# A change to a kernel

A Trainium2 kernel in Tile. Each change is traced through the code before it is run; then its result is given, and at the end why.

## The inputs

From the reference program:

~~~python
kernel_name = 'mk_recurrent_d2_jaxref_r4_2f8faf'
~~~

The reference program's inputs, by name, type and shape:

~~~text
L0_attn_x: float32 [2, 2048, 256]
L0_attn_qkv_w: float32 [256, 768]
L0_attn_qkv_b: float32 [768]
L0_attn_rq_w: float32 [256, 64]
L0_attn_rq_b: float32 [64]
L0_attn_rkv_w: float32 [256, 128]
L0_attn_rkv_b: float32 [128]
L0_attn_rout_w: float32 [64, 256]
L0_attn_rout_b: float32 [256]
L0_attn_out_w: float32 [256, 256]
L0_attn_out_b: float32 [256]
L0_attn_gl_w: float32 [16, 1]
L0_attn_gr_w: float32 [16, 1]
L0_ffn_Wr: float32 [8, 256]
L0_ffn_W1: float32 [8, 256, 1024]
L0_ffn_b1: float32 [8, 1024]
L0_ffn_Wo: float32 [1024, 256]
L0_ffn_bo: float32 [256]
L0_ffn_gamma: float32 [256]
L0_ffn_beta: float32 [256]
L1_attn_ln1_g: float32 [256]
L1_attn_ln1_b: float32 [256]
L1_attn_w_qkv: float32 [256, 768]
L1_attn_b_qkv: float32 [768]
L1_attn_w_out: float32 [256, 256]
L1_attn_b_out: float32 [256]
L1_attn_ln2_g: float32 [256]
L1_attn_ln2_b: float32 [256]
L1_attn_w1: float32 [256, 1024]
L1_attn_b1: float32 [1024]
L1_attn_w2: float32 [1024, 256]
L1_attn_b2: float32 [256]
L1_ffn_wqkv: float32 [2, 256, 1536]
L1_ffn_q_scale: float32 [2, 64]
L1_ffn_k_scale: float32 [2, 64]
L1_ffn_wo: float32 [2, 512, 256]
L1_ffn_ln_g: float32 [2, 256]
L1_ffn_ln_b: float32 [2, 256]
L1_ffn_w1: float32 [2, 256, 1364]
L1_ffn_b1: float32 [2, 1364]
L1_ffn_w2: float32 [2, 682, 256]
L1_ffn_b2: float32 [2, 256]
~~~

## The kernel

This version passes the check below. Parts that the changes do not touch are left out, as marked.

~~~python
from contextlib import ExitStack
import concourse.bass as bass
import concourse.tile as tile
from concourse import mybir
from concourse._compat import with_exitstack
F32 = mybir.dt.float32
AF = mybir.ActivationFunctionType
ALU = mybir.AluOpType
AX = mybir.AxisListType
P = 128
B, S, D = 2, 2048, 256
NT = B * S // P
TPB = S // P
GT = 4
GW = GT * P
NG = NT // GT
GPB = NG // B
E, FF = 8, 1024
I32 = mybir.dt.int32
FT = NT + E - 1
# ... lines 21 to 25 left out
def kernel_body(ctx: ExitStack, tc: tile.TileContext, io: dict, col: dict):
# ... lines 27 to 29 left out
    def sb(pool, shape, tag, bufs=None):
# ... lines 31 to 51 left out
    ati = const.tile([P, NT], I32, name="ati", tag="ati")
# ... lines 53 to 64 left out
    def ln_rsqrt(rs, mv, eps):
        n = mv.shape[1]
        nc.gpsimd.tensor_scalar(rs, mv[:, :, 1], eps, 1.0, ALU.add, ALU.mult)
        nc.gpsimd.tensor_tensor(rs, rs, nhalf[:, 0:n], ALU.pow)
    def normalize(out, in_, mv, rs, i):
        nc.vector.tensor_scalar(out, in_, mv[:, i, 0:1], rs[:, i : i + 1], ALU.subtract, ALU.mult)
    def in_turn(*lanes):
        order = []
        for i, (a, b, lane) in enumerate(lanes):
            total, at = sum(w for w, _ in lane), 0.0
            for w, do in lane:
                order.append((a + (b - a) * (at + w / 2) / total, i, len(order), do))
                at += w
        for _, _, _, do in sorted(order, key=lambda x: x[:3]):
            do()
    def soften(pr, sc, mask, mn):
        nc.vector.tensor_tensor_reduce(pr, sc, mask, 1.0, CAP, ALU.add, ALU.min, mn)
    def weigh16(pool, q, kT, bi, nk, mask, zs, blk, more=None):
        banks = [bank("s") for _ in range(4)]
# ... lines 84 to 139 left out
    def sums():
        return [bank("acc").rearrange("p (b q) -> p b q", q=P) for _ in range(2)]
# ... lines 142 to 146 left out
    def divided(pool, aT, rz):
# ... lines 148 to 152 left out
        for e in range(2):
            h = slice(64 * e, 64 * e + 64)
            nc.vector.tensor_tensor(
# ... lines 156 to 158 left out
                ALU.mult,
            )
        return o
    def project_q(hT, w, q, bq, c):
        mm = bank("s")
# ... lines 164 to 166 left out
        be, bo = bq
        nc.scalar.activation(q[:, :, 0, :], m3, AF.Identity, bias=be[:, c : c + 1], scale=cc("even"))
        nc.vector.tensor_scalar(q[:, :, 1, :], m3, cc("odd"), bo[:, c : c + 1], ALU.mult, ALU.add)
    def project_k(hT, w, kT, bk, c):
        mm = bank("s")
# ... lines 172 to 180 left out
        mm = bank("s")[:, 0 : 2 * P].rearrange("p (b n) -> p b n", b=2)
# ... lines 182 to 194 left out
    def masked_biases(pool, name):
        be = sb(pool, [P, 2], "bqe", 1)
        bo = sb(pool, [P, 2], "bqo", 1)
        b = cols[:, col[name] : col[name] + 2]
        nc.vector.tensor_scalar(be, b, cc("even"), None, ALU.mult)
        nc.vector.tensor_scalar(bo, b, cc("odd"), None, ALU.mult)
# ... lines 201 to 209 left out
        mm = bank("s")[:, 0:D]
# ... lines 211 to 229 left out
    stream = sb(res, [P, NT * D], "stream")
    G = stream.rearrange("p (n d) -> p n d", d=D)
# ... lines 232 to 237 left out
    def rotation_rows(rw, row):
        w = row.rearrange("p (a h d) -> p a h d", a=2, h=2)
        nc.vector.tensor_copy(rw[:, 0:2, :, :], w)
        nc.vector.tensor_scalar(rw[:, 2:4, 0, :], w[:, :, 1, :], -1.0, None, ALU.mult)
# ... lines 242 to 250 left out
    def group(r):
        return slice((r % NG) * GT, (r % NG) * GT + GT)
# ... lines 253 to 258 left out
    def shift(pool, what, r, x, t0=0, nt=GT):
        xs, h = shifted_rows(pool, what, r), x[:, :, P:D]
        b = t0 + nt
        c = min(b, GT - 1)
        nc.sync.dma_start(xs[1:113, t0:b, :], h[0:112, t0:b, :])
        nc.sync.dma_start(xs[113:128, t0:b, :], h[112:127, t0:b, :])
        if t0 < c:
            nc.sync.dma_start(xs[0:1, t0 + 1 : c + 1, :], h[127:128, t0:c, :])
        if b == GT and r % GPB < GPB - 1:
            nc.sync.dma_start(shifted_rows(pool, what, r + 1)[0:1, 0, :], h[127:128, GT - 1, :])
    def gate_head(r):
        x = G[:, group(r), :]
        lane = []
        if r < NG:
# ... lines 273 to 285 left out
            def product(t):
                nc.gpsimd.tensor_tensor(d["sg"][:, t, :], d["sg"][:, t, :], d["yg"][:, t, :], ALU.mult)
# ... lines 288 to 323 left out
    def gate_branch(next_head):
        NR, NM = 2 * NG, 2 * NT
# ... lines 326 to 353 left out
        def weigh64(qT, kT, blk, nk):
            banks = [bank("s") for _ in range(2)]
# ... lines 356 to 394 left out
        x1s, tiles, scores, turns, accs, outs = {}, {}, {}, {}, {}, {}
# ... lines 396 to 414 left out
        def prepare(m):
            l, r, t = m // NT, m // GT, m % GT
            d = tiles[m] = {}
            def begin():
# ... lines 419 to 421 left out
                nc.gpsimd.tensor_tensor(tab, bc(b, 2, [P, 4, 2, 32]), rw[l], ALU.mult)
# ... lines 423 to 452 left out
            def cross(hf):
                if not hf:
                    d["r2"] = sb(pools["scr"], [P, 2, 8, DH], "scr", 5)
                nc.gpsimd.tensor_tensor(
# ... lines 457 to 459 left out
                    ALU.mult,
# ... lines 461 to 468 left out
            def straight():
                nc.vector.tensor_tensor(
# ... lines 471 to 473 left out
                    ALU.mult,
# ... lines 475 to 477 left out
            def scale():
                nc.vector.tensor_tensor(d["sq"], d["sq"], bc(d["inv"], 3, [P, 2, 8, DH]), ALU.mult)
# ... lines 480 to 499 left out
        def sum_block(i):
            n, blk = i // 2, i % 2
            if not blk:
                accs[n] = [
                    bank("acc")[:, 0 : 4 * (DH + 1)].rearrange("p (b u d) -> p b u d", b=2, u=2) for _ in range(2)
# ... lines 505 to 507 left out
        def divide(n):
# ... lines 509 to 514 left out
            for w in range(2):
                nc.vector.tensor_tensor(
                    o[:, :, :, w, :], acc[w][:, :, :, 0:DH], bc(rz[:, w, :, :], 3, [P, 2, 2, DH]), ALU.mult
# ... lines 518 to 534 left out
        def project_tile(n):
# ... lines 536 to 538 left out
            for c in range(4):
                nc.tensor.matmul(
                    mm[:, 0:D],
                    lhsT=oT[:, c // 2, c % 2, :, :].rearrange("p b q -> p (b q)"),
                    rhs=wo[n // NT][:, c, :],
# ... lines 544 to 548 left out
            nc.vector.tensor_tensor(x1s[r][:, t, :], mm[:, 0:D], G[:, n % NT, :], ALU.add)
            if n == NT - 1:
# ... lines 551 to 553 left out
        def finish(n):
            return [(0.5, lambda: divide(n)), (0.5, lambda: turn_out(n)), (1, lambda: project_tile(n))]
        def attention(r):
            lane = []
            for i in range(2 * GT * r, 2 * GT * (r + 1)):
                n, odd = i // 2 - 1, i % 2
                def small(i=i, odd=odd):
                    if i + 1 < 2 * NM:
                        score(i + 1)
                    sum_block(i)
                    if odd and i + 1 < 2 * NM:
                        divide(i // 2)
                lane += [(1, lambda i=i: turn_weights(i)), (1, lambda: None), (1.5, small)]
# ... lines 567 to 571 left out
        def forward(r, t0=0, nt=GT):
            d = {}
            l, g = r // NG, r % NG
            ts, w = range(t0, t0 + nt), nt * P
            def begin():
                d["x1"] = x1s[r]
                shift(pe, "xs_b", r, d["x1"], t0, nt)
                d["mv"] = sb(pe, [P, GT, 2], "f_mv", 2)
                d["rs"] = sb(pe, [P, GT], "f_rs", 2)
                d["h2"] = sb(pe, [P, GT, P], "h2", 1)
# ... lines 582 to 584 left out
            def norm(t):
                xs = shifted["xs_b", r]
                normalize(d["h2"][:, t, :], d["x1"][:, t, 0:P], d["mv"], d["rs"], t)
                normalize(xs[:, t, :], xs[:, t, :], d["mv"], d["rs"], t)
            def turn(c):
                tp = bank("tp")
                for i, t in enumerate(ts):
                    nc.tensor.transpose(
                        tp[:, i * P : (i + 1) * P], shifted["xs_b", r][:, t, :] if c else d["h2"][:, t, :], ident
# ... lines 594 to 597 left out
                else:
                    nc.vector.tensor_scalar(out, tp[:, 0:w], cc(f"d_lg{l}", c), cc(f"d_lb{l}", c), ALU.mult, ALU.add)
            def widen(cs):
# ... lines 601 to 610 left out
                for c in cs:
# ... lines 612 to 618 left out
                    nc.vector.scalar_tensor_tensor(
                        d["u"][0:n, c, 0:w], linear, cc(f"d_b1a{l}", c, n), ge[0:n], ALU.add, ALU.mult
                    )
            def narrow(t):
                x1, i = d["x1"][:, t, :], t - t0
# ... lines 624 to 633 left out
                nc.vector.tensor_tensor(G[:, g * GT + t, :], mm[:, 0:D], x1, ALU.add)
            lane = [(0.1, begin), (3, lambda: None)]
            lane += [(0.7, lambda t=t: moments(t)) for t in ts]
            lane += [(1, lambda: ln_rsqrt(d["rs"][:, t0 : t0 + nt], d["mv"][:, t0 : t0 + nt, :], 1e-5))]
            lane += [(0.5, lambda: None)]
            lane += [(0.7, lambda t=t: norm(t)) for t in ts]
            lane += [(0.7, lambda c=c: turn(c)) for c in range(2)] + [(0.5, lambda: None)]
            lane += [(3.4, lambda c=c: widen(range(c, c + 2))) for c in range(0, HC, 2)]
            if r % NG == NG - 1:
                lane.append((0, (lambda: load_w1(1)) if r < NG else load_c_w1))
            lane += [(2.6, lambda t=t: narrow(t)) for t in ts]
            if l:
                gg = G[:, g * GT + t0 : g * GT + t0 + nt, :]
                lane.append((0.5, lambda: nc.scalar.activation(gg, gg, AF.Silu)))
            if r % NG == NG - 1:
                lane.append((0, (lambda: load_w2(1)) if r < NG else load_c_w2))
# ... lines 650 to 653 left out
        lanes = []
        for r in range(NR):
            lanes.append((r, r + 1, attention(r)))
            ahead = [prepare(m) for m in range(GT * r + 2, min(GT * r + GT + 2, NM))]
            if r == NG - 1:
                ahead.insert(2, [(0, lambda: load_wqkv(1)), (4, lambda: rotation_rows(rw[1], row1)), (4, lambda: None)])
# ... lines 660 to 662 left out
            lanes.append((r, r + (1 if r < NR - 1 else 0.5), sum(ahead, [])))
            if r < NR - 1:
                head = next_head if not r else gate_head(r + 1)
                lanes.append((r - 0.2 if r and r + 1 < NG else r, r + (0.45 if r else 0.35), head))
            if r < NR - 2:
                lanes.append((r + 1.25, r + 2.65, forward(r)) if r < NR - 3 else (r + 1.25, r + 2.35, forward(r)))
        return [prepare(m) for m in range(2)], begin, lanes, forward(NR - 2), [step for _, step in finish(NM - 1)], forward(NR - 1)
    ctx.enter_context(tc.manual_schedule(engines=ordered))
    with ExitStack() as l0_ctx:
        def pool(name, bufs, side, ctx=l0_ctx):
# ... lines 673 to 676 left out
        oh = sb(l0, [P, NT, E], "oh")
# ... lines 678 to 683 left out
        cst_r = sb(ph, [P, GT, D], "sg", 1).rearrange("p t d -> p (t d)")[:, 0 : 2 * (NT * E + E)]
# ... lines 685 to 689 left out
        for g in range(NG):
            xn.append(sb(xp, [P, GT, D], "xn", NG))
# ... lines 692 to 711 left out
        before = cst_a[:, 520:648]
        starts = cst_a[:, 648 : 648 + NT]
        places = cst_a[:, 648 + NT : 648 + NT + 64]
        along, number = (cst_a[:, 648 + NT + 64 + a :][:, 0:n] for a, n in ((0, P), (P, NT)))
# ... lines 716 to 719 left out
        nc.vector.tensor_scalar(brq[:, 0:1], cc("a_brq"), cc("even"), None, ALU.mult)
        nc.vector.tensor_scalar(brq[:, 1:2], cc("a_brq"), cc("odd"), None, ALU.mult)
        logits = [bank("acc") for _ in range(2)]
        def prep(g):
# ... lines 724 to 731 left out
            def scales():
                ln_rsqrt(d["rs"], d["mv"], 1e-5)
                nc.gpsimd.tensor_tensor(d["off"], d["mv"][:, :, 0], d["rs"], ALU.mult)
                nc.gpsimd.tensor_scalar(d["off"], d["off"], -1.0, 0.0, ALU.mult, ALU.add)
# ... lines 736 to 764 left out
        def choose(half):
            ts = slice(half * NT // 2, (half + 1) * NT // 2)
            o, shape = oh[:, ts, :], [P, NT // 2, E]
            lg = logits[half].rearrange("p (t n) -> p t n", n=32)[:, :, 0:E]
            mx = sb(l0, [P, NT // 2], "mx", 2)
            nc.vector.tensor_reduce(mx, lg, AX.X, ALU.max)
            nc.vector.tensor_tensor(o, lg, bc(mx, 2, shape), ALU.is_equal)
            nc.vector.tensor_tensor(o, o, bc(desc, 1, shape), ALU.mult)
# ... lines 773 to 775 left out
        def route():
# ... lines 777 to 791 left out
            def ranks():
                mm = bank("s")
                n = NT * E
# ... lines 795 to 801 left out
                d["rank"] = sb(xr, [P, NT, E], "rank")
# ... lines 803 to 805 left out
            def ends():
                need = sb(xr, [P, E, NT], "need")
                nc.vector.tensor_tensor(need, bc(d["total"], 2, [P, E, NT]), bc(starts, 1, [P, E, NT]), ALU.is_gt)
                ends = [sb(xr, [P, E], f"ends{i}") for i in range(2)]
                nc.vector.tensor_reduce(ends[0], need, AX.X, ALU.add)
                tiles = sb(xr, [P, E], "tiles")
                nc.vector.tensor_copy(tiles, ends[0])
                k, b = 1, 0
                while k < E:
                    nc.vector.tensor_copy(ends[1 - b][:, 0:k], ends[b][:, 0:k])
                    nc.vector.tensor_tensor(ends[1 - b][:, k:E], ends[b][:, k:E], ends[b][:, 0 : E - k], ALU.add)
                    k, b = 2 * k, 1 - b
                d["end"], first = ends[b], ends[1 - b]
                nc.vector.tensor_tensor(first, d["end"], tiles, ALU.subtract)
                nc.vector.tensor_scalar(first, first, float(P), None, ALU.mult)
                d["first"] = first
# ... lines 822 to 829 left out
            def places_of():
                row = d["rank"]
                nc.vector.tensor_tensor(row, row, bc(d["first"], 1, [P, NT, E]), ALU.add)
                nc.vector.tensor_tensor(row, row, oh, ALU.mult)
                at, f, p = (sb(xr, [P, NT], n) for n in ("at", "f", "p"))
                nc.vector.tensor_reduce(at, row, AX.X, ALU.add)
                nc.vector.tensor_scalar(f, at, 1.0 / P, -0.5 + 0.5 / P, ALU.mult, ALU.add)
                nc.vector.tensor_scalar(f, f, 1.5 * 2.0**23, None, ALU.add)
                nc.vector.tensor_scalar(f, f, -1.5 * 2.0**23, None, ALU.add)
                nc.vector.tensor_scalar(p, f, -float(P), None, ALU.mult)
# ... lines 840 to 842 left out
            def tokens_of(g):
                if not g:
                    d["mm"] = bank("s")[:, 0:P]
                    d["pair"] = sb(xr, [P, 64], "pair")
                    nc.gpsimd.tensor_tensor(d["pair"], ident[:, 0:64], ident[:, 64:P], ALU.add)
                ts = slice(g * GT, (g + 1) * GT)
                one = sb(xr, [P, GT, P], "one", 3)
                nc.vector.tensor_tensor(
                    one, bc(d["p"][:, ts], 2, [P, GT, P]), bc(along, 1, [P, GT, P]), ALU.is_equal
                )
                num = sb(xr, [P, GT, 64], "num", 3)
                for t in range(GT):
                    n = g * GT + t
                    nc.vector.tensor_scalar(
                        num[:, t, :], places, d["f"][:, n : n + 1], number[:, n : n + 1], ALU.is_equal, ALU.mult
                    )
                for t in range(GT):
                    h = t % 2
                    nc.tensor.matmul(
# ... lines 862 to 865 left out
                        stop=(g == NG - 1 and t >= GT - 2),
                    )
            def sources():
                both = sb(xr, [P, P], "both")
                nc.vector.tensor_copy(both, d["mm"])
                mm = bank("s")[:, 0:64]
                nc.tensor.matmul(mm, lhsT=both, rhs=d["pair"], start=True, stop=True)
# ... lines 873 to 875 left out
            lane += [(1, f) for f in (counts, ranks, ends, experts_of, places_of)]
            return lane + [(0.7, lambda g=g: tokens_of(g)) for g in range(NG)] + [(0.5, sources)]
# ... lines 878 to 901 left out
        def expert(i):
# ... lines 903 to 915 left out
            def first():
# ... lines 917 to 935 left out
            def second(half):
# ... lines 937 to 948 left out
            def end():
                y = d["y"]
                normalize(y, y, d["mv"], d["rs"], 0)
                nc.gpsimd.tensor_tensor(y, y, late["gamma"], ALU.mult)
                nc.gpsimd.tensor_tensor(y, y, late["beta"], ALU.add)
                nc.sync.dma_start(ysort[i * P : (i + 1) * P, :], y)
            return begin, first, lambda: second(0), lambda: second(1), end
# ... lines 956 to 970 left out
        groups, values, zss, accs, scores, turns, outs, ends = {}, {}, {}, {}, {}, {}, {}, {}
        def head(g):
            d = groups[g] = {}
# ... lines 974 to 976 left out
            def begin():
# ... lines 978 to 983 left out
                if gi:
                    nc.gpsimd.tensor_copy(d["kT"][:, :, 0:P], groups[g - 1]["kT"][:, :, GW:])
                    nc.gpsimd.tensor_copy(d["pooled"], groups[g - 1]["pooled"])
                    nc.gpsimd.tensor_copy(d["rk"], groups[g - 1]["rk"])
# ... lines 988 to 994 left out
            def latent_queries():
# ... lines 996 to 1007 left out
                nc.vector.tensor_scalar(rq[:, :, 1, :], mm, cc("odd"), brq[:, 1:2], ALU.mult, ALU.add)
            def latent_keys():
# ... lines 1010 to 1033 left out
                nc.vector.scalar_tensor_tensor(d["rv"], mm[:, 0:32], 1.0 / 32, brv, ALU.mult, ALU.add)
# ... lines 1035 to 1041 left out
        def score_latent(n, banks):
            g, t = n // GT, n % GT
            rq, rk = groups[g]["rq"], groups[g]["rk"]
# ... lines 1045 to 1069 left out
        def scale_latent(n):
# ... lines 1071 to 1073 left out
            nc.vector.tensor_tensor(pr, pr, bc(zl, 3, [P, 2, 2, 64]), ALU.mult)
        def turn_latent(n):
            pr, _ = scores.pop(("latent", n))
# ... lines 1077 to 1083 left out
        def total_latent(n):
            accs[n] = sums()
            pt, rv = turns.pop(("latent", n)), groups[n // GT]["rv"]
# ... lines 1087 to 1097 left out
        def score(i):
# ... lines 1099 to 1101 left out
            d = groups[n // GT]
# ... lines 1103 to 1114 left out
        def latent_out(n):
            d = outs[n] = {}
            def take():
                d["latT"] = sb(pa, [64, 2, 64], "latT")
                for v in range(2):
# ... lines 1120 to 1122 left out
                    first, second = (cols[h, col[name] : col[name] + 1] for name in ("first", "second"))
                    nc.scalar.activation(lat, acc[:, :, 0, :], AF.Copy, scale=first)
                    nc.vector.scalar_tensor_tensor(lat, acc[:, :, 1, :], second, lat, ALU.mult, ALU.add)
            def spread():
# ... lines 1127 to 1144 left out
                nc.gpsimd.tensor_tensor(d["g2"], rem, bc(gr, 1, [P, 16, 16]), ALU.mult)
            return take, spread
        def finish(n):
            d = outs[n]
            def take():
# ... lines 1150 to 1154 left out
            def divide():
                d["o"] = divided(pa, d["aT"], zss.pop(n))
            lo = lambda: d["o"].rearrange("p b v s d -> p (b v s) d")
            def weigh():
                d["g1"] = sb(pa, [P, 16, 16], "g1")
                nc.gpsimd.tensor_tensor(d["g1"], lo(), bc(gl, 1, [P, 16, 16]), ALU.mult)
# ... lines 1161 to 1166 left out
            def mix():
                nc.vector.tensor_scalar(d["gate"], d["gate"], 1.0, None, ALU.add)
                nc.vector.reciprocal(d["gate"], d["gate"])
                nc.vector.tensor_tensor(lo(), lo(), bc(d["gate"], 2, [P, 16, 16]), ALU.mult)
                nc.gpsimd.tensor_tensor(lo(), lo(), d["rem"], ALU.add)
            def back():
# ... lines 1173 to 1178 left out
            return [take, divide, weigh, gate, mix, back, out]
        def attention(g):
            lane = []
            none = lambda: None
            for n in range(GT * g, GT * (g + 1)):
                divide, weigh, gate, mix, back, out = ends[n - 1] if n else [none] * 6
                take_latent, spread = latent_out(n)
                take, *ends[n] = finish(n)
                ahead = [none] * 3
                if n + 1 < NT:
                    ahead = [lambda f=f, n=n: f(n + 1) for f in (scale_latent, turn_latent, project_values)]
                def small(i, before):
                    turn(i, 1)
                    for f in before:
                        f()
                    if i + 2 < 2 * NT:
                        score(i + 2)
                    total(i)
                first, second = (lambda i=i: turn(i, 0) for i in (2 * n, 2 * n + 1))
                latent = [lambda n=n: total_latent(n), take_latent]
                lane += [(1, first), (1.2, none), (0.8, divide), (0.3, weigh), (0.5, none)]
                lane += [(2.4, lambda n=n, latent=latent: small(2 * n, latent)), (0.3, gate), (1, none), (0.6, spread), (2, none)]
                lane += [(1, second), (0.3, ahead[0]), (0.3, mix), (1.7, none)]
                lane += [(2.4, lambda n=n: small(2 * n + 1, [])), (0.5, take), (0.7, none), (0.6, ahead[2]), (0.7, none)]
                lane += [(0.4, back), (0.7, none), (0.3, ahead[1]), (0.7, none), (0.5, out), (0.5, none)]
            return lane
        in_turn(*((0.25 * g, 0.25 * g + 1.5, prep(g)) for g in range(NG)), (2.3, 2.4, [(1, lambda: choose(0))]))
        ahead = [lambda: project_values(0), lambda: score(0), lambda: score(1)]
        in_turn((0, 1, route()), (0.85, 1.25, head(0)), (1.2, 1.4, [(1, f) for f in ahead]))
# ... lines 1208 to 1211 left out
        weight = sum(w for w, _ in flow) / sum(shares)
# ... lines 1213 to 1215 left out
            pools["tiles"] = tiles_ctx.enter_context(tc.tile_pool(name="tiles", bufs=2, side="right"))
# ... lines 1217 to 1221 left out
        for g in range(NG):
            lanes = [(0, 1, attention(g))]
            if g < NG - 1:
                lanes.append((0.05, 0.75, head(g + 1)))
            share, due = [], due + weight * shares[g]
            while flow and (due > 0 or g == NG - 1):
                due -= flow[0][0]
                share.append(flow.pop(0))
            if g == NG - 1:
                share.append((0.1, experts_done))
            if share:
                lanes.append((0, shares[g] if g == NG - 1 else 1, share))
            if g == NG - 2:
                lanes.append((0.5, 1, [(1, lambda: load_wqkv(0)), (1, load_rotation)]))
            if g == NG - 1:
                first, second = first_tiles
                (_, fetch), *rest = gate_head(0)
                lanes += [(0.02, 0.04, [(1, fetch), (1, lambda: rotation_rows(rw0, row0))])]
                at = shares[g]
                lanes += [(at, 0.62, rest), (0.64, 1, next_head[:AHEAD])]
                lanes += [(0.66, 0.96, first), (0.85, 1.2, second)]
                lanes.append((1, 1.2, [(1, lambda i=i: ends[NT - 1][i]()) for i in range(6)]))
            in_turn(*lanes)
    wd = ctx.enter_context(tc.tile_pool(name="wd", bufs=1, side="left"))
    pe = ctx.enter_context(tc.tile_pool(name="pe", bufs=2, side="left"))
    def main_branch(open_pc):
        pc = None
        bout = b2 = bv = bq = zero_v = None
        def constants():
            nonlocal bout, b2, bv, bq, zero_v
            t = sb(pe, [P, TPB - GT, 4, 32], "base", 1).rearrange("p n a d -> p (n a d)")
            nc.sync.dma_start(t[:, 0:512], io["rows_c"].to_broadcast([P, 512]))
# ... lines 1254 to 1263 left out
        groups, values, zss, accs, scores, turns, outs, ends = {}, {}, {}, {}, {}, {}, {}, {}
# ... lines 1265 to 1268 left out
        def head(g):
            d = groups[g] = {}
# ... lines 1271 to 1277 left out
            def scales():
                v, rs, r2 = d["mv"][:, :, 1], d["rs"], d["r2"]
                ln_rsqrt(rs, d["mv"], 1e-5)
                nc.gpsimd.tensor_tensor(r2, rs, rs, ALU.mult)
                nc.gpsimd.tensor_tensor(r2, r2, v, ALU.mult)
                nc.gpsimd.tensor_scalar(r2, r2, 1e-5, 1.0, ALU.add, ALU.mult)
                nc.gpsimd.tensor_tensor(r2, r2, nhalf[:, 0:GT], ALU.pow)
                nc.gpsimd.tensor_tensor(r2, r2, rs, ALU.mult)
# ... lines 1286 to 1299 left out
            def keys(c):
                if not c:
                    d["kT"] = [room(g, f"kT{v}", P + GW) for v in range(2)]
                    for v, kT in enumerate(d["kT"]):
                        if gi:
                            nc.gpsimd.tensor_copy(kT[:, 64:P], groups[g - 1]["kT"][v][:, GW + 64 :])
# ... lines 1306 to 1319 left out
        def affine(out, tp, c, scale, shift):
            if c:
                nc.scalar.activation(out, tp, AF.Identity, bias=cc(shift, c), scale=cc(scale, c))
            else:
                nc.vector.tensor_scalar(out, tp, cc(scale, c), cc(shift, c), ALU.mult, ALU.add)
        def project_values(n):
            values[n] = project_v(pc, groups[n // GT]["hT"], cw["qkv"], bv, n % GT)
        def score(i):
            n, blk = i // 2, i % 2
            if not blk:
                zss[n] = sb(pc, [P, 2, 2, 4], "zs", 3)
            g, zs = groups[n // GT], zss[n]
            bi = 2 * (n % GT) + blk
            banks = [bank("s")[:, 0 : 2 * P].rearrange("p (v n) -> p v n", v=2) for _ in range(4)]
            for v in range(2):
                for st, sc in enumerate(banks):
                    h = slice(32 * st, 32 * st + 32)
                    nc.tensor.matmul(
                        sc[:, v, :],
                        lhsT=g["q"][v][h, bi, :, :].rearrange("p e q -> p (e q)"),
                        rhs=g["kT"][v][h, 64 + 64 * bi : 192 + 64 * bi],
                        start=True,
                        stop=True,
                    )
            scores[i] = []
            for st, sc in enumerate(banks):
                pr = sb(pc, [P, 2, 2, 64], "pr", 8)
                mn = sb(pc, [P, 2], "mn", 16)
                for v in range(2):
                    soften(
                        pr[:, :, v, :],
                        sc[:, v, :].rearrange("p (k j) -> p k j", j=64),
                        mask_c.rearrange("p (k j) -> p k j", j=64),
                        mn[:, v : v + 1],
                    )
                for v in range(2):
                    w = pr[:, :, v, :]
                    nc.scalar.activation(
                        w, w, AF.Exp, bias=mn[:, v : v + 1], scale=-1.0, accum_out=zs[:, v, blk, st : st + 1]
                    )
                scores[i].append(pr)
        def turn_weights(i):
            turns[i] = []
            for j, prs in enumerate((scores[i][0:2], scores.pop(i)[2:4])):
                tp = bank("tp")
                for a, pr in enumerate(prs):
                    for k in range(2):
                        at = (2 * a + k) * P
                        nc.tensor.transpose(
                            tp[:, at : at + P], pr[:, k, :, :].rearrange("p v j -> p (v j)"), ident
                        )
                pt = sb(pc, [P, 2, 2, P], "pt", 2)
                copy(j, pt.rearrange("p a k q -> p (a k q)"), tp)
                turns[i] += [pt[:, a, :, :] for a in range(2)]
        def total(i):
            n, blk = i // 2, i % 2
            if not blk:
                accs[n] = sums()
            before_v = values[n - 1] if n % TPB else zero_v
            vs = [(before_v, 1), (values[n], 0), (values[n], 1)][blk : blk + 2]
            collect16(turns.pop(i), accs[n], blk, 2, [vt[:, h, :] for vt, h in vs])
        def finish(n):
            d = {}
            g, t = n // GT, n % GT
            def take():
                nc.vector.reciprocal(zss[n], zss[n])
                d["aT"] = sums_out(pc, accs.pop(n))
            def divide():
                d["o"] = divided(pc, d["aT"], zss.pop(n))
            def back():
                d["oT"] = turned_out(pc, d["o"].rearrange("p b v s d -> p b (v s d)"))
            def out():
                if not t:
                    groups[g]["y"] = sb(pe, [P, GT, D], "x1", 3)
                nc.vector.tensor_tensor(
                    groups[g]["y"][:, t, :], times_out(d["oT"], cw["out"]), groups[g]["x"][:, t, :], ALU.add
                )
            return [take, divide, back, out]
        def attention(g):
            lane = []
            none = lambda: None
            for n in range(GT * g, GT * (g + 1)):
                divide, back, out = ends[n - 1] if n else [none] * 3
                take, *ends[n] = finish(n)
                ahead = (lambda n=n: project_values(n + 1)) if n + 1 < NT else none
                def small(i):
                    if i + 2 < 2 * NT:
                        score(i + 2)
                    total(i)
# ... lines 1409 to 1418 stand in the diff
            def moments(t):
                if t == t0:
                    d["mv"] = sb(pc, [P, GT, 2], "f_mv")
                    d["rs"] = sb(pc, [P, GT], "f_rs")
                ln_moments(pc, d["mv"], t, [groups[g]["y"][:, t, :]])
            def norm(t):
                if t == t0:
                    d["h2"] = sb(pc, [P, GT, D], "h2", 1)
                y = groups[g]["y"][:, t, :]
                normalize(d["h2"][:, t, :], y, d["mv"], d["rs"], t)
                nc.gpsimd.tensor_tensor(y, y, b2, ALU.add)
            def turn(c):
                if not c:
                    d["h2T"] = sb(pe, [P, 2, GW], "h2T", 1)
                tp = bank("tp")
                for i, t in enumerate(ts):
                    nc.tensor.transpose(tp[:, i * P : (i + 1) * P], d["h2"][:, t, c * P : (c + 1) * P], ident)
                affine(d["h2T"][:, c, 0:w], tp[:, 0:w], c, "c_ln2_g", "c_ln2_b")
            def again(t):
                if (t - t0) % 2 == 0:
# ... lines 1439 to 1444 stand in the diff
                    d["m"] = [u[:, c, :] for c in range(HC)] + [sb(pe, [P, GW], "ge") for _ in range(8 - HC)]
                for c in cs:
                    mm = bank("s")[:, 0:w]
                    for k in range(2):
                        nc.tensor.matmul(
                            mm,
                            lhsT=cw["w1"][:, k, c * P : (c + 1) * P],
                            rhs=d["h2T"][:, k, 0:w],
                            start=(k == 0),
                            stop=(k == 1),
                        )
                    nc.scalar.activation(d["m"][c][:, 0:w], mm, AF.Gelu, bias=cc("c_b1", c))
            def narrow(t):
                mm = bank("s")[:, 0:D]
                i = t - t0
                for c in range(8):
                    nc.tensor.matmul(
# ... lines 1462 to 1470 stand in the diff
            lane += [(1, lambda: None)]
# ... lines 1472 to 1482 stand in the diff
            if g < NG - 1:
                lanes.append((g + 0.02, g + 0.72, head(g + 1)))
# ... lines 1485 to 1494 stand in the diff
        pools["tasks"] = pd_ctx.enter_context(tc.tile_pool(name="pd", bufs=2, side="left"))
        def open_pc():
            pd_ctx.close()
            tiles_ctx.close()
            return end_ctx.enter_context(tc.tile_pool(name="pc", bufs=2, side="left"))
        head_c, enter, begin_c, next_c, lanes_c, finale = main_branch(open_pc)
        begin_d()
        end, start = 2 * NG, 2 * NG + 0.12
        lanes = list(lanes_d)
        lanes.append((end - 0.52, end, head_c))
        lanes.append((end - 0.75, end, last_but_one[:-6]))
        none = lambda: None
        steps = [divide_d, none, turn_d, none, project_d, enter, begin_c, none, next_c, none]
        lanes.append((end, start, [(1, step) for step in steps]))
        lanes.append((end, start, last_but_one[-6:]))
        lanes.append((start + 0.05, start + 1.25, last_d))
        lanes += [(start + a, start + b, lane) for a, b, lane in lanes_c]
        in_turn(*lanes)
        finale()
def _constants():
    import numpy as np
    i, j = np.arange(P)[:, None], np.arange(P)[None, :]
    r = i % 64
    j3 = np.arange(192)[None, :]
    mask_a = [np.where((j3 >= np.maximum(r, low)) & (j3 < r + 128), 0.0, BIG) for low in (1, 0)]
    mask_c = np.where(j <= r + 64, 0.0, BIG)
    mask_d = np.where((j3 >= r) & (j3 <= r + 128), 0.0, BIG)
    mask_lat = np.where(j - 64 < r // 32, 0.0, BIG)
    desc = np.broadcast_to(E - np.arange(E), (P, E))
    starts = np.broadcast_to(P * np.arange(NT), (P, NT))
    places = np.broadcast_to(np.arange(64), (P, 64))
    number = P * np.arange(NT)[None, :] + i
    cst = np.concatenate([np.eye(P), mask_c, mask_d], 1).astype(np.float32)
    cst_a = np.concatenate([*mask_a, mask_lat, desc, i < j, starts, places, np.broadcast_to(j, (P, P)), number], 1).astype(np.float32)
    te, e8 = np.arange(NT * E), np.arange(E)
    same = te[:, None] % E == np.concatenate([te, e8])[None, :] % E
    upto = np.concatenate([te // E, np.full(E, NT)])[None, :] > te[:, None] // E
    cst_r = (same & upto).astype(np.float32)
    f = np.float32
    half = np.arange(0, DH, 2, dtype=f)
    inv_freq = (f(1.0) / (f(10000.0) ** (half / f(DH)))).astype(f)
    t = np.arange(S, dtype=f)
    freqs = t[:, None] * inv_freq[None, :]
    base = (half + f(0.4 * DH)) / f(1.4 * DH)
    power = (t - f(S // 2)) / f(64.0)
    scale = base[None, :] ** power[:, None]
    cos, sin = np.cos(freqs), np.sin(freqs)
    rot = np.stack([f(-8.0) * cos * scale, cos / scale, f(-8.0) * sin * scale, sin / scale], 1).astype(f)
    return cst, cst_a, cst_r, np.ascontiguousarray(rot)
_DIRECT = [
    "L0_attn_x", "L0_attn_qkv_w", "L0_attn_rq_w", "L0_attn_rkv_w",
    "L0_ffn_Wo", "L1_attn_w_qkv", "L1_attn_w1", "L1_attn_w2",
    "L1_ffn_wqkv",
]
def _layout(a):
    import numpy as np
    d = {n: a[n] for n in _DIRECT}
    d["WrT"] = a["L0_ffn_Wr"].T
    w1 = a["L0_ffn_W1"].reshape(E, 2, P, FF).transpose(0, 2, 1, 3).reshape(E, P, 2 * FF)
    b1 = a["L0_ffn_b1"].reshape(E, FF // P, P).transpose(0, 2, 1)
    d["W1b"] = np.concatenate([w1, b1], 2)
    d["cst"], d["cst_a"], d["cst_r"], d["rot"] = _constants()
    w1 = np.zeros((2, D, 2 * HC - 1, P), np.float32)
    lin, gate = (a["L1_ffn_w1"][..., HID * h : HID * (h + 1)] for h in range(2))
    full = HC - 1
    w1[:, :, 0 : 2 * full : 2] = gate[..., : full * P].reshape(2, D, full, P)
    w1[:, :, 1 : 2 * full : 2] = lin[..., : full * P].reshape(2, D, full, P)
    w1[:, :, 2 * full, : HID - full * P] = lin[..., full * P :]
    w1[:, :, 2 * full, 64 : 64 + HID - full * P] = gate[..., full * P :]
    d["d_w1"] = w1.reshape(2, D, (2 * HC - 1) * P)
    w2 = np.zeros((2, HC * P, D), np.float32)
    w2[:, :HID] = a["L1_ffn_w2"]
    d["d_w2"] = w2
    d["d_wo"] = a["L1_ffn_wo"].reshape(2, 2, 2, 2, DH, D).transpose(0, 3, 2, 1, 4, 5).reshape(2, INNER, D)
    col, parts = {}, []
    def add(name, v):
        v = np.asarray(v, np.float32).reshape(-1)
        n = -(-v.size // P)
        c = np.zeros(n * P, np.float32)
        c[: v.size] = v
# ... lines 1575 to 1581 left out
    add("first", odd == 0)
    add("second", odd == 1)
# ... lines 1584 to 1614 left out
    d["rows_c"] = row(a["L1_attn_b_out"], a["L1_attn_b2"])
# ... lines 1616 to 1634 left out
~~~

## The check

Each version is built for the chip and then run in the instruction-level simulator with its race detector on. The run must end, and the outputs must be finite and agree with the reference within bounds. A version can fail by a data race, a semaphore race, a deadlock, NaN or inf, wrong values, a read of memory that it has not written, or a refusal by the build. The simulator fills memory that was never written with NaN and refuses most reads of bytes that still belong to an earlier tile. Tile gives a tile its slot at its first write; tiles of one tag take their slots in the order in which the code first writes them, while other ready work may be reordered; a deadlock over slots is found when the kernel is built. The race detector takes semaphore waits and drains, with what follows from them, as order. Queue order serves between TensorE's matmuls and transposes, except in the row-tile case below; on another engine it does not order a compute instruction's write after an earlier compute instruction's read, whatever the distance. It also counts as data races, when nothing orders them, two engines on one PSUM bank and 32-partition quadrant, reads included; two matmuls from different row tiles of one tiling mode into one bank and quadrant; and two Pool instructions in which different Q7 cores both read or both write the same 16 partitions, the cores being counted from each operand's start partition. A wait on an engine's compute instruction covers its earlier compute instructions. Most reads of SBUF or PSUM bytes last written under another tensor's name are refused, padding included.

## Change 1, to the kernel above

~~~diff
--- before.py
+++ after.py
@@ -1409,10 +1409,15 @@
                 first, second = (lambda i=i: turn_weights(i) for i in (2 * n, 2 * n + 1))
                 lane += [(1, first), (1.2, none), (0.7, divide), (0.6, none)]
                 lane += [(1.2, lambda n=n: small(2 * n)), (1.8, none), (0.5, back), (1, none)]
+                if n == NT - 1:
+                    lane += [(1, second), (0.5, none), (0.5, out), (0, last_rows[0]), (0.3, last_rows[1]), (0.3, last_rows[2]), (0.7, none)]
+                    lane += [(1.2, lambda n=n: small(2 * n + 1)), (0.3, take), (0.5, none)]
+                    continue
                 lane += [(1, second), (2, none)]
                 lane += [(1.2, lambda n=n: small(2 * n + 1)), (0.3, take), (0.8, none), (0.5, out), (0.8, none), (1, ahead), (0.6, none)]
             return lane
         def forward(g, t0=0, nt=GT):
+            single = nt == 1
             d = {}
             ts = range(t0, t0 + nt)
             w = nt * P
@@ -1439,6 +1444,10 @@
                     d["rr"] = sb(pe, [P, GT, P], "xs_b", 2).rearrange("p (a b) n -> p a (b n)", a=2)
                 d["r", t] = d["rr"][:, (t - t0) % 2, :]
                 nc.sync.dma_start(d["r", t], rows_r[:, g * GT + t, :])
+            def gated(t):
+                out = groups[g]["y"][:, t, :]
+                nc.gpsimd.tensor_tensor(out, out, G[:, g * GT + t, :], ALU.mult)
+                nc.gpsimd.tensor_tensor(out, out, d["r", t], ALU.add)
             def widen(cs):
                 if not cs[0]:
                     u = sb(pe, [P, HC, GW], "u", 1)
@@ -1462,9 +1471,13 @@
                         mm, lhsT=d["m"][c][:, i * P : (i + 1) * P], rhs=cw["w2"][:, c, :], start=(c == 0), stop=(c == 7)
                     )
                 out = groups[g]["y"][:, t, :]
-                nc.vector.tensor_tensor(out, mm, out, ALU.add)
-                nc.gpsimd.tensor_tensor(out, out, G[:, g * GT + t, :], ALU.mult)
-                nc.gpsimd.tensor_tensor(out, out, d["r", t], ALU.add)
+                if single:
+                    x = groups[g]["x"][:, t, :]
+                    nc.vector.tensor_tensor(x, mm, G[:, g * GT + t, :], ALU.mult)
+                    nc.vector.tensor_tensor(out, x, out, ALU.add)
+                else:
+                    nc.vector.tensor_tensor(out, mm, out, ALU.add)
+                    gated(t)
                 nc.sync.dma_start(yout[:, g * GT + t, :], out)
             lane = [(0.7, lambda t=t: moments(t)) for t in ts]
             lane += [(0.5, lambda: ln_rsqrt(d["rs"][:, t0 : t0 + nt], d["mv"][:, t0 : t0 + nt, :], 1e-5))]
@@ -1472,11 +1485,17 @@
             lane += [(0.7, lambda t=t: norm(t)) for t in ts] + [(0.3, lambda: None)]
             lane += [(0.7, lambda c=c: turn(c)) for c in range(2)] + [(0.7, lambda: None)]
             lane += [(3.4, lambda c=c: widen((c, c + 1))) for c in range(0, 8, 2)]
-            lane += [(0, lambda t=t: again(t)) for t in ts]
+            if single:
+                lane.insert(0, (0, lambda: again(t0)))
+                lane.append((1, lambda: gated(t0)))
+            else:
+                lane += [(0, lambda t=t: again(t)) for t in ts]
             return lane + [(3.4, lambda t=t: narrow(t)) for t in ts]
         def begin():
             project_values(0)
             score(0)
+        pair, before_last, alone = forward(NG - 1, 0, 2), forward(NG - 1, 2, 1), forward(NG - 1, 3, 1)
+        last_rows = [f for _, f in before_last]
         lanes = []
         for g in range(NG):
             lanes.append((g, g + 1, attention(g)))
@@ -1485,10 +1504,16 @@
             if g < NG - 3:
                 lanes.append((g + 1.27, g + 2.6, forward(g)))
         lanes += [(NG - 1.73, NG - 0.6, forward(NG - 3)), (NG - 0.73, NG - 0.25, forward(NG - 2))]
-        lanes.append((NG - 0.24, NG, forward(NG - 1, 0, 2)))
+        lanes.append((NG - 0.24, NG, pair[:-2]))
         def finale():
-            in_turn((0, 0.6, [(1, step) for step in ends[NT - 1]]), (0, 1, forward(NG - 1, 2, 1)))
-            in_turn((0, 1, forward(NG - 1, 3, 1)))
+            divide, back, out = ends[NT - 1]
+            (_, first), (_, second) = pair[-2:]
+            (_, _, _, _, norm_b, _, turn_b, turn_b2, _, *widen_b, gated_b, narrow_b) = last_rows
+            (rows_c, mom_c, scale_c, _, norm_c, _, turn_c, turn_c2, _, *widen_c, gated_c, narrow_c) = [f for _, f in alone]
+            order = [first, norm_b, divide, turn_b, turn_b2, second, rows_c, back, widen_b[0], out, mom_c, scale_c]
+            order += [*widen_b[1:], gated_b, norm_c, turn_c, turn_c2, narrow_b, *widen_c, gated_c, narrow_c]
+            for step in order:
+                step()
         return [(0.1, constants)] + head(0), enter, begin, lambda: score(1), lanes, finale
     with ExitStack() as end_ctx:
         pd_ctx = ExitStack()
~~~

### Trace

1. The diff by hunk.
- `attention(g)`: for n = NT-1 the tail becomes second, out, `last_rows[0..2]`, small, take, then `continue`.
- `forward`: adds `single = nt == 1`.
- `gated(t)`: holds the two Pool operations on `groups[g]["y"]`, `G` and `d["r", t]`.
- `narrow(t)`: a single tile writes mm*G into `groups[g]["x"][:, t, :]`, then adds it to y. Otherwise it keeps the old arithmetic.
- Lane build: a single tile gets `again` first and `gated` before narrow. Tag `xs_b`, 2 buffers.
- `pair`, `before_last`, `alone` are built early, and the pair lane loses its two narrows.
- `finale`: an explicit list. Tags `h2`, `h2T`, `u`, `ge`, `f_mv`, `f_rs`, `xs_b`; PSUM banks `s`, `tp`.

2. Does the unpacking fit? The single lane is again, moments, ln_rsqrt, none (`lane += [(1, lambda: None)]`), norm, none, turn, turn, none, four widens, gated, narrow: 15 entries. The `before_last` pattern takes four blanks, norm_b, a blank, two turns, a blank, `*widen_b`, gated_b, narrow_b. That fixes 11 names and leaves 4 widens. The pattern for `alone` names the first three instead and has the same count. `ends[NT-1]` holds three functions, because `take, *ends[n] = finish(n)` strips one of four. `last_rows` is bound before `attention(g)` is called, so the closure finds it.

3. Timing in the last attention lane, g = 7, tiles 28 to 31. A normal tile weighs 16.2. The last weighs 8 + 3.3 + 2 = 13.3, so the total is 61.9. `out` of tile 29 is centred in tile 30's turn at 32.4 + 13.3 + 0.25 = 45.95, which is 0.742. `pair` starts at 0.76; its lane without narrows weighs 20.3, so moments(0) sits near 0.764 and moments(1) near 0.772. Is y[:, 1] written before moments(1) reads it? Yes, 0.742 precedes 0.772. `out` of tile 27 sits at 13.55/61.9 = 0.219, before forward(6) begins at 0.27.

4. Does `last_rows[1]`, moments(2), read y[:, 2] too early? At n = 31 the name `out` belongs to tile 30, whose t is 2, and it stands before `last_rows[0]` in the same lane. Its `back` stands earlier still. take(31) follows small(63), which calls total(63), so `accs` and `zss` are complete. `ahead` would have been `none` for n = 31, so nothing is lost by `continue`.

5. Tag `xs_b`, two slots. forward(6) uses two tiles and its narrows end by 0.75. `before_last` writes its tile at 58.6/61.9 = 0.947. `pair` writes one at its lane's end, 1.0. Live then: two. In `finale`, `first` and `second` read the pair tile through `gated(t)`; rows_c comes after `second`, while the `before_last` tile stays live until gated_b. Two live again, so a slot is free for rows_c. Suppose instead the slot had to be the `before_last` one: the sync queue would hold rows_c until gated_b on Pool. gated_b needs norm_b and the earlier row DMA, and no sync instruction stands between rows_c and gated_b in the list. Neither choice makes a cycle.

6. Tag `u`, one slot, and the `ge` tiles. Pair's `m` is read by `first` and `second`; widen_b[0], which creates the next `u`, comes after both. narrow_b stands before `*widen_c`. No owner is overtaken in this list.

7. Tag `h2`, one slot: pair's turns run in the lane, norm_b writes next, turn_b and turn_b2 read, and norm_c comes later. `h2T`, one slot: pair's widens end in the lane; turn_b writes, all of widen_b reads, then turn_c writes. `f_mv` and `f_rs` have two slots: `before_last` takes its `f_mv` at 0.949 and its `f_rs` one step later, after forward(6) has normalized, and `alone` takes its own at mom_c and scale_c, when pair's norms are done.

8. Tile 31 in `finale`: divide, back, out, then mom_c reading y[:, 3]. The first read follows the write. scale_c reads `d["mv"]` after mom_c. norm_c then adds b2 to y, and gated_c follows it.

9. Values. The old form was ((y + b2) + mm)*G + r. The new single form makes (y + b2)*G + r in `gated`, then adds mm*G. Does b2 come in before gating? norm_b precedes gated_b, and norm_c precedes gated_c. `nc.sync.dma_start(yout...)` still follows the final add. The algebra is equal, with only rounding changed.

10. The new write into `groups[g]["x"][:, t, :]`. x is read by `out` of the same tile as a residual; out(30) runs in the lane and out(31) before mom_c, both before the narrows. The tile was already read over D columns, so the shape fits. Its allocation is in omitted head lines; group 7 is the last, with no later head to fill x. Were x a view of G, the elementwise overwrite of mm*G would still follow gated's read. Write after Pool's or DMA's read is covered by Tile's dependency tracking.

11. Operand rules. `nc.vector.tensor_tensor(x, mm, G..., ALU.mult)` has one PSUM input, and the Trainium skill's PSUM page limits VectorE to one tensor input from PSUM. The next add has both inputs in SBUF over all partitions. Pool touches only SBUF in `gated`. Its two operations and the b2 add all start at the same partition, so each core stays with its own 16.

12. PSUM. mm from `bank("s")` is used up within each narrow or widen; `tp` within each turn. out(31) lies between widen_b[0] and mom_c and uses its own bank. No bank is held across the steps of `order`, and two engines meet on a bank only through a tracked dependency.

13. Weighing. Counts, live slots, first writes and algebra all close. The riskiest new access is rows_c taking an `xs_b` slot while the `before_last` rows are live; it closes by `second` preceding rows_c in `order`. The write into x rests partly on omitted allocation lines, but its printed readers all come earlier. The forecast is that the version passes.

Verdict before the run: it passes the check (chance of passing: 88 in 100).

### Result

The version passed the check. It also gave the right result on a Trainium2 chip.

## Why change 1 passed

A near version deadlocked:

~~~text
DeadlockException: Deadlock detected!
Tile h2_34248 (needed by I-34249, InstTensorScalarPtr from kernel.py::70) is waiting for a slot of tag 'h2' (without tag= or offset=, a tile's tag is its name) of pool 'pc' (bufs=1); all of that tag's slots are held by h2_34164.
If the tiles on a line above must be live at the same time, raise bufs= for their tag or give some of them another tag.
  line 1655, in kernel: with tile.TileContext(nc) as tc:
~~~

From that version to this one:

~~~diff
--- before.py
+++ after.py
@@ -1473,6 +1473,7 @@
                 out = groups[g]["y"][:, t, :]
                 if single:
-                    nc.vector.tensor_tensor(d["h2"][:, t, :], mm, G[:, g * GT + t, :], ALU.mult)
-                    nc.vector.tensor_tensor(out, d["h2"][:, t, :], out, ALU.add)
+                    x = groups[g]["x"][:, t, :]
+                    nc.vector.tensor_tensor(x, mm, G[:, g * GT + t, :], ALU.mult)
+                    nc.vector.tensor_tensor(out, x, out, ALU.add)
                 else:
                     nc.vector.tensor_tensor(out, mm, out, ALU.add)
@@ -1510,5 +1511,5 @@
             (_, _, _, _, norm_b, _, turn_b, turn_b2, _, *widen_b, gated_b, narrow_b) = last_rows
             (rows_c, mom_c, scale_c, _, norm_c, _, turn_c, turn_c2, _, *widen_c, gated_c, narrow_c) = [f for _, f in alone]
-            order = [rows_c, first, norm_b, divide, turn_b, turn_b2, second, back, widen_b[0], out, mom_c, scale_c]
+            order = [first, norm_b, divide, turn_b, turn_b2, second, rows_c, back, widen_b[0], out, mom_c, scale_c]
             order += [*widen_b[1:], gated_b, norm_c, turn_c, turn_c2, narrow_b, *widen_c, gated_c, narrow_c]
             for step in order:
~~~

The tightest place is tag `h2`, which has one slot: `d["h2"] = sb(pc, [P, GT, D], "h2", 1)`. The new `order` overlaps two single-tile forwards. `norm_c`, which first writes the last tile's `h2`, stands before `narrow_b`, which ends the tile before it. So `before_last` must be finished with its `h2` by then. It is. Its last readers are `turn_b` and `turn_b2`, because `narrow` uses `x = groups[g]["x"][:, t, :]` as scratch for `mm*G`.

The near version wrote and read `d["h2"][:, t, :]` in `narrow`. That kept the old `h2` live until `narrow_b`, while the earlier `norm_c` waited for the slot. The message fits: `h2_34248`, needed by an `InstTensorScalarPtr` (the form `normalize` issues), waits on `h2_34164` in pool `pc` with `bufs=1`. The two are likely `alone`'s tile and `before_last`'s. The rule comes from the message and the statement of the check: a slot is taken at first write, and first writes of one tag keep code order.

The `x` rows are free. Their printed reader, the residual add in `out`, comes before each narrow, and group 7 is the last. The other edit, moving `rows_c` behind `second`, concerns `xs_b`, which the message does not name. Its effect alone was not run.

The trace in hindsight. Step 7 decided it: one `h2` slot, filled by `norm_b`, read by the turns, then taken by `norm_c`. It did not say that this holds only because `narrow` leaves `h2` alone; step 10 covers the replacement, `x`. Recounted: 15 lane entries, 11 fixed names plus 4 widens, tile weights 16.2 and 13.3, total 61.9, and positions 0.742, 0.764, 0.772, 0.219, 0.947 and 0.949 all agree. Step 13 ranked `rows_c` and `xs_b` as riskiest, though step 5 had found no cycle either way; the near run broke on `h2`. Step 10 rested on left-out allocation lines for `x`; the pass and the correct chip result settle that doubt for this version.

To carry over. When a reordered tail, in a kernel whose engine order is pinned as here by `tc.manual_schedule`, starts the next tile before the previous one's last step, find the last use of every tile whose tag has one slot, scratch uses included, and check that it precedes the next first write of that tag.
